# A change to a kernel

A Trainium2 kernel in raw Bass for eight cores. Each change is traced through the code before it is run; then its result is given, and at the end why.

## The inputs

From the reference program:

~~~python
kernel_name = 'mk_hybrid_d1_jaxref_1024_564f90'
~~~

The reference program's inputs, by name, type and shape, before any split over the cores:

~~~text
L0_attn_a_x: float32 [8, 4096, 1024]
L0_attn_a_Wq: float32 [2048, 1024]
L0_attn_a_Wkv_down: float32 [64, 1024]
L0_attn_a_Wk_up: float32 [2048, 64]
L0_attn_a_Wv_up: float32 [2048, 64]
L0_attn_a_Wo: float32 [1024, 2048]
L0_attn_b_q_w: float32 [1024, 1024]
L0_attn_b_q_b: float32 [1024]
L0_attn_b_k_w: float32 [1024, 1024]
L0_attn_b_k_b: float32 [1024]
L0_attn_b_v_w: float32 [1024, 1024]
L0_attn_b_v_b: float32 [1024]
L0_attn_b_out_w: float32 [1024, 1024]
L0_attn_b_out_b: float32 [1024]
L0_attn_b_proj: float32 [256, 64]
L0_attn_b_gamma: float32 [1024]
L0_attn_b_beta: float32 [1024]
L0_ffn_router_indices: int32 [2048, 2]
L0_ffn_routing_weights: float32 [2048, 8]
L0_ffn_gate_up_proj: float32 [8, 1024, 2048]
L0_ffn_gate_up_proj_bias: float32 [8, 2048]
L0_ffn_down_proj: float32 [8, 1024, 1024]
L0_ffn_down_proj_bias: float32 [8, 1024]
~~~

## The kernel

This version passes the check below. Parts that the changes do not touch are left out, as marked.

~~~python
import numpy as np
from contextlib import ExitStack
import concourse.bass as bass
import concourse.mybir as mybir
from concourse.bass_utils import run_bass_kernel_spmd
F32 = mybir.dt.float32
F16 = mybir.dt.float16
I32 = mybir.dt.int32
AX = mybir.AxisListType.X
AF = mybir.ActivationFunctionType
OP = mybir.AluOpType
NCORES = 8
T = 4096
D = 1024
NT = T // 128
A_HEADS = 8
B_HEADS = 16
LN2_EPS = 1e-6
# ... lines 19 to 24 stand in the diff
    rw = np.asarray(routing_weights)
    ntok, topk = ri.shape
    groups, rows, base, slot_of = [], [], 0, np.zeros((ntok, topk), dtype=np.int32)
    for e in range(N_EXP):
        toks = [(t, j) for t in range(ntok) for j in range(topk) if int(ri[t, j]) == e]
        parts = -(-len(toks) // MAXG)
        for q in range(parts):
            a, b = len(toks) * q // parts, len(toks) * (q + 1) // parts
            tile0, n = len(rows) // 128, b - a
            for i, (t, j) in enumerate(toks[a:b]):
# ... lines 35 to 39 left out
    GT = len(rows) // 128
# ... lines 41 to 44 left out
    return dict(GT=GT, groups=groups, idx=np.ascontiguousarray(np.concatenate([gidx, didx], axis=1)),
                wtok=np.ascontiguousarray(wtok))
def build_program(rt):
    nc = bass.Bass("TRN2", target_bir_lowering=False)
    GT, groups = rt["GT"], rt["groups"]
    din = lambda n, sh, dt=F32: nc.dram_tensor(n, sh, dt, kind="ExternalInput").ap()
# ... lines 51 to 56 left out
    qw = din("qw", [D, D]); kw = din("kw", [D, D]); vw = din("vw", [D, D]); ow = din("ow", [D, D])
# ... lines 58 to 61 left out
    W1p = din("W1p", [N_EXP, D, 2048])
    W2 = din("W2", [N_EXP, D, D])
    b1cols = din("b1cols", [128, 16 * N_EXP])
# ... lines 65 to 70 left out
    dsc = lambda n, sh, dt=F32: nc.dram_tensor(n, sh, dt, kind="Internal").ap()
# ... lines 72 to 74 left out
    W1c = dsc("W1c", [N_EXP * 1024, 2048], F16)
    W2c = dsc("W2c", [N_EXP * 1024, 1024], F16)
    Bc = dsc("Bc", [4 * 1024, 1024], F16)
    es = ExitStack()
    with es:
        A1 = es.enter_context(nc.sbuf_tensor("A1", [128, 32768], F16))
        A2 = es.enter_context(nc.sbuf_tensor("A2", [128, 24576], F16))
        A3 = es.enter_context(nc.sbuf_tensor("A3", [128, 40960], F16))
        id_sb = es.enter_context(nc.sbuf_tensor("id_sb", [128, 128], F16))
        tri_sb = es.enter_context(nc.sbuf_tensor("tri_sb", [128, 128], F16))
# ... lines 85 to 90 stand in the diff
        idxT = es.enter_context(nc.sbuf_tensor("idxT", [128, GT + 32], I32))
        wtk = es.enter_context(nc.sbuf_tensor("wtk", [128, 32], F32))
        st_a = es.enter_context(nc.sbuf_tensor("st_a", [128, 2 * 4 * 12], F32))
        mv_a = es.enter_context(nc.sbuf_tensor("mv_a", [128, 2 * 4 * 2], F32))
        rs_a = es.enter_context(nc.sbuf_tensor("rs_a", [128, 2 * 4 * 3], F32))
        scp = [es.enter_context(nc.psum_tensor(f"sc{i}", [128, 1024], F32)) for i in range(2)]
        pv = [es.enter_context(nc.psum_tensor(f"pv{i}", [128, 512], F32)) for i in range(4)]
        pb = [scp[0].ap()[:, 0:512], scp[0].ap()[:, 512:1024], scp[1].ap()[:, 0:512], scp[1].ap()[:, 512:1024],
              pv[0].ap(), pv[1].ap()]
        pt = [pv[2].ap().bitcast(F16), pv[3].ap().bitcast(F16)]
        def v1(ar, c0, cols):
            return ar.ap()[:, c0:c0 + cols]
        def vf(ar, c0, cols_f32):
            return ar.ap().bitcast(F32)[:, c0 // 2:c0 // 2 + cols_f32]
        XT = [[v1(A1, g * 4096 + kc * 512, 512) for kc in range(8)] for g in range(8)]
# ... lines 106 to 112 stand in the diff
        xb_n = [v1(A2, 18432 + i * 1024, 1024) for i in range(4)] + \
               [v1(A3, 36864 + i * 1024, 1024) for i in range(4)]
        xt_n = [vf(A3, i * 2048, 1024) for i in range(8)]
        wq_stage = [v1(A3, 16384 + i * 1024, 1024) for i in range(16)]
        wo_stage = [v1(A3, i * 2048, 2048) for i in range(8)]
        woT = [v1(A3, 16384 + i * 1024, 1024) for i in range(8)]
        xr_n = [vf(A1, i * 2048, 1024) for i in range(4)]
# ... lines 120 to 128 stand in the diff
        stf = [vf(A1, 24704 + j * 520, 260) for j in range(8)]
        st16b = [v1(A1, 28864 + j * 260, 260) for j in range(8)]
        st16r = [v1(A1, 30944 + i * 260, 260) for i in range(2)]
        att = [v1(A1, 31984, 512), v1(A4, 2048, 512)]
        MVB = vf(A1, 32496, 64)
        RSB = vf(A1, 32624, 32)
        bnI, bnO, bnR = [st_a.ap()[:, i:i + 12] for i in (0, 12, 24)]
        mvO, mvR = [st_a.ap()[:, i:i + 2] for i in (36, 38)]
        vvB, yyB, ttB = [st_a.ap()[:, i:i + 1] for i in (40, 41, 42)]
        vvP, yyP, ttP = [st_a.ap()[:, i:i + 2] for i in (44, 46, 48)]
        rsO, rsR = [st_a.ap()[:, i:i + 1] for i in (50, 51)]
# ... lines 140 to 156 left out
        xnB = [v1(A4, i * 1024, 1024) for i in range(2)]
# ... lines 158 to 165 left out
        ITT = [v1(A3, 10240, 5120), v1(A3, 32768, 5120)]
        dgS = [v1(A3, i * 1024, 1024) for i in range(8)]
        dsS = [v1(A1, 16384 + i * 1024, 1024) for i in range(4)]
        b1c = vf(A4, 2048, 128)
# ... lines 170 to 173 left out
        def S(name):
            if name not in sems:
                sems[name] = es.enter_context(nc.semaphore(name))
            return sems[name]
# ... lines 178 to 185 left out
        NPAIR = A_HEADS // 2
        NIT = NPAIR * 8
# ... lines 188 to 190 left out
        FILL = []
        for _it in range(NIT + 1):
# ... lines 193 to 195 left out
            if NPAIR <= _it < NIT - NPAIR:
                _f += [("q", _it // NPAIR + 1, _it % NPAIR)]
            if 1 <= _it <= 4:
                _f += [("m", _it - 1, _h) for _h in range(2)]
            if 4 <= _it < NIT:
                _f += [("o", _it - 4, _h) for _h in range(2)]
            if _it == NIT:
                _f += [("o", _i, _h) for _i in range(NT - 4, NT) for _h in range(2)]
            FILL.append(_f)
        FG = [x for f in FILL for x in f]
# ... lines 206 to 211 stand in the diff
            if n <= 16:
                return spread[16 - n:]
            return list(range(4, 8)) + list(range(NT - n + 4, NT)) if n > 20 else [4, 6, 8, 10] + list(range(12, n + 8))
        NSLOT = 64
        NCH = NSLOT + 8
        TAIL = NSLOT - 8
        def has_x(s):
            return s % 2 == 0 and (s + 10) // 2 < NT
# ... lines 220 to 243 left out
        BF_AT = {u: n for n, u in enumerate(BF)}
# ... lines 245 to 251 left out
        def dve_rsqrt(v, sem, m, vv, yy, tt):
            v.tensor_scalar(tt.bitcast(I32), vv.bitcast(I32), 1, None, OP.arith_shift_right).then_inc(S(sem), 1)
            v.wait_ge(S(sem), m + 1)
            v.tensor_scalar(yy.bitcast(I32), tt.bitcast(I32), -1, RSQRT_SEED, OP.mult, OP.add
                            ).then_inc(S(sem), 1)
            v.wait_ge(S(sem), m + 2)
            for r in range(3):
                v.tensor_tensor(tt, yy, yy, OP.mult).then_inc(S(sem), 1)
                v.wait_ge(S(sem), m + 3 * r + 3)
                v.scalar_tensor_tensor(tt, tt, -0.5, vv, OP.mult, OP.mult).then_inc(S(sem), 1)
                v.wait_ge(S(sem), m + 3 * r + 4)
# ... lines 263 to 281 stand in the diff
            return pb[n % 6]
        def pre_take(e, n):
            e.wait_ge(S("pre_pe"), n + 1)
            return pb[n % 6]
        def ptn_fill(t, u):
            if u >= 2:
                t.wait_ge(S("ptn_ev"), u - 1)
# ... lines 289 to 292 left out
        def gp_rows_ready(g, p):
            if p == 0:
                g.wait_ge(S("fil"), FG_AT[("q", NG - 1, NPAIR - 1)] + 1)
            for q in range(2):
                g.wait_ge(S(f"d_xn{q}"), 16 * 8 * (p + 1))
            if p == 1:
                g.wait_ge(S("b_v"), 2 * NT)
        def gp_rows_in(g, p, u0, u1):
            for u in range(u0, min(u1, GT)):
                if u >= NX:
                    g.wait_ge(S("f_tr"), p * GT + u - NX + 1)
                g.indirect_dma_start(xgS[u % NX], None, xnd, bass.IndirectOffsetOnAxis(idxT.ap()[:, u:u + 1], 0)
                                     ).then_inc(S(f"d_gx{u % NX}"), 16)
        def gp_rows_out(g, p):
            g.wait_ge(S("f_up"), (p + 1) * NJ)
            for q in range(4):
                g.wait_ge(S(f"d_ds{q}"), 16 * (p + 1) * n_of(q, 4, GT))
            for q in range(32):
                if q >= 8:
                    g.wait_ge(S("f_cb"), p * 16 + (q - 8) // 2 + 1)
                g.indirect_dma_start(dgS[q % 8], None, Dd,
                                     bass.IndirectOffsetOnAxis(idxT.ap()[:, GT + q:GT + q + 1], 0)
                                     ).then_inc(S(f"d_dg{q % 8}"), 16)
        def gp_program(g):
            g.dma_start(out=kvst[0:64, :], in_=Wkv).then_inc(S("d_kv"), 16)
            for dst, w in ((kust, Wku), (vust, Wvu)):
                g.dma_start(out=dst.rearrange("p (c w) -> p c w", c=16),
                            in_=w.rearrange("(c p) w -> c p w", p=128).transpose([1, 0, 2])
                            ).then_inc(S("d_kv"), 16)
            for c in range(16):
                g.dma_start(out=wq_stage[c], in_=Wq[c * 128:(c + 1) * 128, :]).then_inc(S("d_wq"), 16)
            g.wait_ge(S("xb"), NT)
# ... lines 325 to 351 stand in the diff
                                ).then_inc(S("p_nr"), 1)
                g.wait_ge(S("p_nr"), 12 * n + 1)
                for r in range(3):
                    g.tensor_tensor(tt, yy, yy, OP.mult).then_inc(S("p_nr"), 1)
                    g.wait_ge(S("p_nr"), 12 * n + 4 * r + 2)
                    g.tensor_tensor(tt, tt, vv, OP.mult).then_inc(S("p_nr"), 1)
                    g.wait_ge(S("p_nr"), 12 * n + 4 * r + 3)
                    g.tensor_scalar(tt, tt, -0.5, 1.5, OP.mult, OP.add).then_inc(S("p_nr"), 1)
                    g.wait_ge(S("p_nr"), 12 * n + 4 * r + 4)
# ... lines 361 to 366 stand in the diff
                g.wait_ge(S("b_rs"), i + 1)
                if i >= 2:
                    g.wait_ge(S("b_fin"), i - 1)
                g.tensor_scalar(r, x, MVB[:, 2 * i:2 * i + 1], RSB[:, i:i + 1], OP.subtract, OP.mult
                                ).then_inc(S("b_pa"), 1)
                g.wait_ge(S("b_pa"), i + 1)
# ... lines 373 to 379 stand in the diff
                    gp_rows_in(g, 1, 0, NX)
                if s % 2 == 1:
                    if s >= 7 and (s - 7) // 2 < NT:
                        prep((s - 7) // 2)
                    xin, xout = norms_of(s)
                    lanes = [i for i in range(2) if (xin, xout)[i] is not None]
# ... lines 386 to 388 left out
                    for i in lanes:
                        if i == 0:
                            g.wait_ge(S("b_agi"), xin + 1)
                            g.tensor_scalar(vvP[:, 0:1], MVB[:, 2 * xin + 1:2 * xin + 2], LN_EPS, None, OP.add
                                            ).then_inc(S("p_vv"), 1)
                        else:
                            g.wait_ge(S("b_ago"), xout + 1)
                            g.tensor_scalar(vvP[:, 1:2], mvO[:, 1:2], LN2_EPS, None, OP.add).then_inc(S("p_vv"), 1)
                        nv += 1
                    g.wait_ge(S("p_vv"), nv)
                    root(vvP[:, c0:c1], c0, c1, n)
                    n += 1
                    if xin is not None:
                        g.tensor_tensor(RSB[:, xin:xin + 1], yyP[:, 0:1], ttP[:, 0:1], OP.mult).then_inc(S("b_rs"), 1)
                    if xout is not None:
                        if xout > 0:
                            g.wait_ge(S("b_fin"), xout)
                        g.tensor_tensor(rsO, yyP[:, 1:2], ttP[:, 1:2], OP.mult).then_inc(S("b_ro"), 1)
                elif s >= 10 and (s - 10) // 2 < 16:
                    k = (s - 10) // 2
                    g.wait_ge(S("r_ag"), 16 + k + 1)
                    if n > 0 and norms_of(s - 1)[0] is not None:
                        g.wait_ge(S("b_rs"), norms_of(s - 1)[0] + 1)
                    g.tensor_scalar(vvP[:, 0:1], mvR[:, 1:2], LN_EPS, None, OP.add).then_inc(S("p_vv"), 1)
                    nv += 1
                    g.wait_ge(S("p_vv"), nv)
                    root(vvP[:, 0:1], 0, 1, n)
                    n += 1
                    g.wait_ge(S("r_xn"), 16 + k)
                    g.tensor_tensor(rsR, yyP[:, 0:1], ttP[:, 0:1], OP.mult).then_inc(S("r_rs"), 1)
            gp_rows_in(g, 1, NX, GT)
            gp_rows_out(g, 1)
        def sp_w1(s, p, g, q):
            sl, e = (g + 1) % 2, groups[g][0]
            s.wait_ge(S(f"d_cast{e % 2}"), 96 * (e // 2 + 1))
            if g >= 2:
                s.wait_ge(S("f_up"), p * NJ + 8 * (g - 1))
            s.dma_start(out=W1S[sl].rearrange("p (k w) -> p k w", k=8)[:, 2 * q:2 * q + 2, :],
                        in_=W1c.rearrange("(a p) w -> a p w", p=128)[
                            groups[g][0] * 8 + 2 * q:groups[g][0] * 8 + 2 * q + 2, :, :].transpose([1, 0, 2])
                        ).then_inc(S(f"d_w1{sl}"), 16)
        def sp_w2(s, p, g):
            e = groups[g][0]
            s.wait_ge(S(f"d_cast{e % 2}"), 96 * (e // 2 + 1))
# ... lines 433 to 465 left out
        def sp_ffn(s, p):
# ... lines 467 to 485 left out
            dst = xres if p == 0 else out
            for i in range(16):
                s.wait_ge(S("f_cb"), p * 16 + i + 1)
                s.dma_start(out=dst[i * 128:(i + 1) * 128, :], in_=xcS[i % 8]).then_inc(S(f"d_cs{i % 8}"), 16)
# ... lines 490 to 502 left out
        def sp_program(s):
            for dst, src in ((id_sb.ap()[:, :], identity), (tri_sb.ap()[:, :], trimask),
                             (qb8.ap()[:, :], qbcol), (kb8.ap()[:, :], kbcol), (idxT.ap()[:, :], idx_in),
                             (wtk.ap()[:, :], wtok_in)):
                s.dma_start(out=dst, in_=src).then_inc(S("d_const"), 16)
            s.dma_start(out=pstage, in_=proj4).then_inc(S("d_const"), 16)
            for i in range(NT):
# ... lines 510 to 512 left out
            s.wait_ge(S("pre_pe"), NPRE)
            for i in range(NT + 3):
                if i < NT:
                    if i >= 4:
# ... lines 517 to 534 stand in the diff
                    s.dma_start(out=xres[k * 128:(k + 1) * 128, :], in_=xr_n[k % 4]).then_inc(S(f"d_st{k % 4}"), 16)
                    if k < 16:
                        s.wait_ge(S("r_xn"), k + 1)
                        s.dma_start(out=xnd[k * 128:(k + 1) * 128, :], in_=xnB[k % 2]).then_inc(S(f"d_xn{k % 2}"), 16)
# ... lines 539 to 547 left out
            def xo_in(i):
                if i >= 3:
                    s.wait_ge(S(f"d_bst{i % 3}"), 16 * (i // 3))
                    if i - 3 < 16:
                        s.wait_ge(S("r_xn"), 16 + i - 2)
# ... lines 553 to 559 left out
            for sl in range(2, NCH + 1):
                if sl % 2 == 0:
# ... lines 562 to 564 left out
                    if k >= 0:
                        s.wait_ge(S("b_fin"), k + 1)
                        dst = xres if k < 16 else out
                        s.dma_start(out=dst[k * 128:(k + 1) * 128, :], in_=xoB[k % 3]).then_inc(S(f"d_bst{k % 3}"), 16)
                elif sl >= 11:
                    k = (sl - 11) // 2
                    if k < 16:
                        s.wait_ge(S("r_xn"), 16 + k + 1)
                        s.dma_start(out=xnd[k * 128:(k + 1) * 128, :], in_=xnB[1]).then_inc(S(f"d_xn{k % 2}"), 16)
# ... lines 574 to 579 left out
                if sl == NSLOT + 1:
                    s.wait_ge(S("b_tr"), NSLOT)
                    s.dma_start(out=b1c, in_=b1cols).then_inc(S("d_b1"), 16)
# ... lines 583 to 634 left out
        def pe_b_v(t, n):
            i, half = n // 2, n % 2
# ... lines 637 to 639 left out
            for kc in range(8):
                mm = t.matmul(bank, xt[:, kc * 512 + (i % 4) * 128:kc * 512 + (i % 4) * 128 + 128],
                              vwB[kc][:, half * 512:(half + 1) * 512], start=(kc == 0), stop=(kc == 7))
            mm.then_inc(S("b_v"), 1)
        def pe_b_qk(t, s, w):
# ... lines 645 to 647 left out
            for kc in range(8):
                mm = t.matmul(bank, (qwB, kwB)[w][kc][:, j * 128:(j + 1) * 128],
                              XTB[b % 2][:, kc * 512:(kc + 1) * 512], start=(kc == 0), stop=(kc == 7))
            mm.then_inc(S("b_qk"), 1)
        def pe_b_feat(t, s, f):
# ... lines 653 to 657 left out
            if f < 4:
# ... lines 659 to 662 left out
                for h in range(2):
                    mm = t.matmul(pair[:, h * 512:(h + 1) * 512], neghalf.ap()[h * 64:(h + 1) * 64, 0:128],
                                  sq[h * 64:(h + 1) * 64, :], start=False, stop=True)
            else:
                for tt in range(2):
# ... lines 668 to 672 left out
                    for h in range(2):
                        o = h * 512 + tt * 256
                        mm = t.matmul(pair[:, o:o + 256], sq[h * 64:(h + 1) * 64, c0:c0 + 128],
                                      neghalf.ap()[h * 64:(h + 1) * 64, :], start=False, stop=True)
            mm.then_inc(S("b_ft"), 1)
        def pe_b_at(t, s):
            t.wait_ge(S("b_exp"), 6 * s + 4)
            pair = b_pair(t, ("at", s))
            for c in range(4):
                for h in range(2):
                    for mc in range(2):
                        o = mc * 1024 + h * 512 + c * 128
                        mm = t.matmul(pair[:, (c * 2 + h) * 128:(c * 2 + h + 1) * 128], kpT[s % 2][:, o:o + 128],
                                      qpT[s % 2][:, o:o + 128], start=(mc == 0), stop=(mc == 1))
            mm.then_inc(S("b_at"), 1)
        def pe_b_ato(t, s):
            t.wait_ge(S("b_exp"), 6 * s + 4)
            bank = b_bank(t, ("t", s))
            for p in range(2):
                for h in range(2):
                    for mc in range(2):
                        o = mc * 1024 + h * 512 + p * 256
                        mm = t.matmul(bank[:, (p * 2 + h) * 128:(p * 2 + h + 1) * 128], kpT[s % 2][:, o:o + 128],
                                      qpT[s % 2][:, o + 128:o + 256], start=(mc == 0), stop=(mc == 1))
            mm.then_inc(S("b_tt"), 1)
        def pe_b_step(t, s, p):
# ... lines 699 to 701 left out
            if p == 0 or b < 7:
# ... lines 703 to 705 left out
                for h in range(2):
                    for mc in range(2):
                        for c in (2 * p, 2 * p + 1):
                            v0 = c * 1040 + (2 * j + h) * 65
                            o = h * 1024 + c * 256 + mc * 128
                            mm = t.matmul(pv[3].ap()[:, (h * 2 + mc) * 65:(h * 2 + mc + 1) * 65],
# ... lines 712 to 726 left out
            for c in (2 * p, 2 * p + 1):
                for h in range(2):
# ... lines 729 to 737 left out
                    for i, (lhs, rhs) in enumerate(parts):
                        mm = t.matmul(pv[2].ap()[:, o:o + 65], lhs, rhs, start=(i == 0), stop=(i == len(parts) - 1))
# ... lines 740 to 746 left out
        def pe_b_out(t, n):
            i, half = n // 2, n % 2
# ... lines 749 to 751 left out
            for j in range(8):
                o = j * 512 + (i % 4) * 128
                mm = t.matmul(bank, aTB[b % 2][:, o:o + 128], owB[j][:, half * 512:(half + 1) * 512],
# ... lines 755 to 766 left out
        def pe_ffn(t, p):
            for g, (e, tile0, tiles, n, base) in enumerate(groups):
# ... lines 769 to 771 left out
                for j in range(8):
# ... lines 773 to 775 left out
                    for half in range(2):
                        if q > 0:
                            t.wait_ge(S(("f_g", "f_u")[half]), q)
                        for k in range(8):
                            for wi in range(2):
                                c0 = k * 2048 + j * 256 + half * 128
                                mm = t.matmul(scp[half].ap()[:, wi * 512:wi * 512 + w], W1S[sl][:, c0:c0 + 128],
# ... lines 783 to 791 left out
                for tt in range(tiles):
                    m = min(128, n - tt * 128)
                    for half in range(2):
# ... lines 795 to 797 left out
                        for k in range(8):
                            mm = t.matmul(pv[half].ap()[0:m, :], ITT[g % 2][:, k * 640 + tt * 128:k * 640 + tt * 128 + m],
# ... lines 800 to 802 left out
        def pe_b(t):
# ... lines 804 to 815 left out
            for half in range(2):
                bank = b_bank(t, ("b", half))
                for kc in range(8):
                    mm = t.matmul(bank, vbx[:, kc * 128:(kc + 1) * 128], owB[kc][:, half * 512:(half + 1) * 512],
# ... lines 820 to 861 left out
        def pe_program(t):
# ... lines 863 to 881 left out
            def latent(g, n):
                t.wait_ge(S("ptn_ev"), rows_before(g))
                bank = pre_fill(t, n)
                for kc in range(8):
                    mm = t.matmul(bank, wkv2[:, kc * 128:(kc + 1) * 128], XT[g][kc],
                                  start=(kc == 0), stop=(kc == 7))
                mm.then_inc(S("pre_pe"), 1)
            def latent_rows(g, u):
                t.wait_ge(S("pre_a"), g + 1 if g < 4 else g + 1 + 8 + 2 * NPAIR)
                bank = ptn_fill(t, u)
                for q in range(4):
                    kt = g * 4 + q
# ... lines 894 to 896 left out
            for g in range(NG + 2):
# ... lines 898 to 905 left out
                if g == 4:
                    t.wait_ge(S("d_wq"), 256)
                    for kc in range(8):
                        bank = pre_fill(t, n)
                        for h in range(A_HEADS):
                            for m in range(2):
                                mm = t.matmul(bank[:, h * 64:(h + 1) * 64],
# ... lines 913 to 915 left out
                        mm.then_inc(S("pre_pe"), 1)
                        n += 1
                    t.wait_ge(S("pre_a"), 4 + 8)
                    for qb in range(2):
                        for j in range(NPAIR):
                            bank = pre_fill(t, n)
                            for kc in range(8):
                                mm = t.matmul(bank, GTh[kc][:, j * 128:(j + 1) * 128], XT[qb][kc],
                                              start=(kc == 0), stop=(kc == 7))
# ... lines 925 to 931 stand in the diff
                j, qb = it % NPAIR, it // NPAIR
                if x >= 2:
                    t.wait_ge(S("exp"), x - 1)
                if kt == 0 and qb > 1:
                    t.wait_ge(S("fil_ev"), FG_AT[("q", qb, j)] + 1)
                for hh in range(2):
                    r0 = hh * 64
                    mm = t.matmul(scp[x % 2].ap()[:, hh * 512:(hh + 1) * 512],
                                  latT2[r0:r0 + 64, kt * 128:(kt + 1) * 128],
                                  qab[qb % 2][j][r0:r0 + 64, :], start=True, stop=True)
                mm.then_inc(S("score"), 1)
            def piece(group, i):
# ... lines 944 to 948 left out
                if kind == "q":
                    mm = t.matmul(bank, GTh[i][:, b * 128:(b + 1) * 128], XT[a][i], start=(i == 0), stop=(i == 7))
                elif kind == "w":
                    t.wait_ge(S("d_wo"), 128)
                    for rr in range(8):
                        mm = t.transpose(bank.bitcast(F16)[:, rr * 128:(rr + 1) * 128],
                                         wo_stage[rr][:, a * 128:(a + 1) * 128], id_sb.ap())
                elif kind == "m":
                    hh, m = i // 2, i % 2
                    c = (a * 2 + hh) * 2 + m
                    if i == 0:
                        t.wait_ge(S("fil_ev"), FG_AT[("w", 4 * a + 3, 0)] + 1)
                    mm = t.matmul(bank[hh * 64:(hh + 1) * 64, :], vust[:, c * 64:(c + 1) * 64],
                                  woT[c % 8][:, b * 512:(b + 1) * 512], start=(m == 0), stop=(m == 1))
# ... lines 963 to 974 stand in the diff
                todo = [(x, i) for x in FILL[it] for i in range(PIECES[x[0]])]
                at = fill_at(it)
                for kt in range(NT):
                    x = it * NT + kt
# ... lines 979 to 997 stand in the diff
            for group in FILL[NIT]:
                for i in range(PIECES[group[0]]):
                    piece(group, i)
# ... lines 1001 to 1005 left out
        def act_ffn(a, p):
            def rows_in(g):
                if g >= 2:
                    a.wait_ge(S("f_up"), p * NJ + 8 * (g - 1))
                for tt in range(groups[g][2]):
                    u = groups[g][1] + tt
                    a.wait_ge(S("f_tr"), p * GT + u + 1)
# ... lines 1013 to 1036 left out
        def act_b_v(a, n):
            i, half = n // 2, n % 2
# ... lines 1039 to 1043 left out
            a.copy(vB[b % 2].rearrange("p (t h w) -> p t h w", t=4, w=65)[:, i % 4, half * 8:half * 8 + 8, 0:64],
                   pv[BG_AT[("v", n)] % 2].ap().rearrange("p (h w) -> p h w", w=64)).then_inc(S("b_vev"), 1)
# ... lines 1046 to 1050 left out
        def act_b_exp(a, s, f):
# ... lines 1052 to 1057 left out
            src = scp[BF_AT[("f", 6 * s + f)] % 2].ap()
            if f < 4:
                dst = (qpT if f < 2 else kpT)[s % 2][:, (f % 2) * 1024:(f % 2 + 1) * 1024]
            else:
                dst = kpN[s % 2].rearrange("p (h x) -> p h x", h=2)[:, :, (f - 4) * 512:(f - 3) * 512]
                src = src.rearrange("p (h x) -> p h x", h=2)
# ... lines 1064 to 1069 left out
        def act_b_state(a, s, p):
# ... lines 1071 to 1074 left out
            if p == 1:
                a.wait_ge(S("b_num"), 2 * s + 1)
                dst = st16b[j]
            else:
                if s >= 2:
                    a.wait_ge(S("b_num"), 2 * s - 2)
                dst = st16r[s % 2]
# ... lines 1082 to 1131 left out
        def act_program(a):
# ... lines 1133 to 1137 left out
            cp.then_inc(S("ptn_ev"), 1)
            u += 1
            def roots(g):
                a.wait_ge(S("n_rcp"), g + 1)
                o = (g % 2) * 12
                a.activation(rs_a.ap()[:, o + 8:o + 12], rs_a.ap()[:, o + 4:o + 8], AF.Sqrt
                             ).then_inc(S("n_rstd"), 1)
            def rows_in(g, u):
                for q in range(4):
                    bank = ptn_take(a, u)
                    a.copy(v1(A1, g * 4096, 4096).rearrange("p (c w) -> p c w", c=8)[:, :, q * 128:(q + 1) * 128],
                           bank.rearrange("p (c w) -> p c w", c=8)).then_inc(S("ptn_ev"), 1)
                    u += 1
                return u
            def take(n, dst):
                bank = pre_take(a, n)
                a.copy(dst, bank).then_inc(S("pre_a"), 1)
            roots(0)
            roots(1)
            for g in range(NG + 2):
                if g < NG:
                    u = rows_in(g, u)
                if 1 <= g < NG - 1:
                    roots(g + 1)
                if 1 <= g <= NG:
                    take(n, latT2[:, (g - 1) * 512:g * 512])
# ... lines 1164 to 1171 stand in the diff
                        take(n, GTh[kc])
                        n += 1
                    for qb in range(2):
                        for j in range(NPAIR):
                            take(n, qab[qb][j])
# ... lines 1177 to 1185 stand in the diff
        def dve_ffn(v, p):
            v.wait_ge(S("d_b1"), 16 * (p + 1))
            for g, (e, tile0, tiles, n, base) in enumerate(groups):
                w = (n + 1) // 2
                if g >= 2:
                    v.wait_ge(S("f_dn"), p * ND + 2 * (groups[g - 2][1] + groups[g - 2][2]))
                for j in range(9):
                    q = p * NJ + 8 * g + j
                    if j < 8:
# ... lines 1195 to 1198 left out
                        v.tensor_scalar(gS[q % 2][:, 0:2 * w].rearrange("p (x w) -> p x w", x=2),
                                        scp[0].ap().rearrange("p (x w) -> p x w", x=2)[:, :, 0:w],
                                        b1c[:, bg:bg + 1], 7.0, OP.add, OP.min).then_inc(S("f_g"), 1)
                        v.wait_ge(S("f_up"), q + 1)
                        v.tensor_scalar(uS[q % 2][:, 0:2 * w].rearrange("p (x w) -> p x w", x=2),
                                        scp[1].ap().rearrange("p (x w) -> p x w", x=2)[:, :, 0:w],
                                        b1c[:, bu:bu + 1], 7.0, OP.add, OP.min).then_inc(S("f_u"), 1)
                    if j > 0:
                        v.wait_ge(S("f_s"), q)
                        z = sS[(q - 1) % 2][:, 0:2 * w]
                        v.tensor_tensor(z, gS[(q - 1) % 2][:, 0:2 * w], z, OP.mult).then_inc(S("f_t"), 1)
                    if j < 8:
                        y = uS[q % 2][:, 0:2 * w]
                        v.wait_ge(S("f_u"), q + 1)
                        v.tensor_scalar(y, y, -7.0, 1.0, OP.max, OP.add).then_inc(S("f_c"), 1)
                    if j > 0:
                        v.wait_ge(S("f_t"), q)
                        v.wait_ge(S("f_c"), q)
                        v.tensor_tensor(ITT[g % 2][:, (j - 1) * 640:(j - 1) * 640 + 2 * w], uS[(q - 1) % 2][:, 0:2 * w],
                                        z, OP.mult).then_inc(S("f_i"), 1)
# ... lines 1219 to 1221 left out
                for tt in range(tiles):
                    u, m = tile0 + tt, min(128, n - tt * 128)
                    if u >= 4:
                        v.wait_ge(S(f"d_ds{u % 4}"), 16 * (p * n_of(u % 4, 4, GT) + u // 4))
                    for half in range(2):
                        v.wait_ge(S("f_dn"), p * ND + 2 * u + half + 1)
                        v.tensor_tensor(dsS[u % 4][0:m, half * 512:(half + 1) * 512], pv[half].ap()[0:m, :],
                                        b2S[g % 2][0:m, half * 512:(half + 1) * 512], OP.add).then_inc(S("f_dev"), 1)
# ... lines 1230 to 1239 left out
        def dve_b_stats(v, src, bn, mv, sem, ag, n):
            for half in range(2):
                op = v.bn_stats(bn[:, half * 6:half * 6 + 6], src[:, half * 512:(half + 1) * 512])
            op.then_inc(S(sem), 1)
            v.wait_ge(S(sem), n)
            v.bn_aggr(mv, bn).then_inc(S(ag), 1)
# ... lines 1246 to 1283 left out
            v.tensor_scalar(xnB[1], xoB[i % 3], mvR[:, 0:1], rsR, OP.subtract, OP.mult).then_inc(S("r_xn"), 1)
# ... lines 1285 to 1318 left out
        def dve_b_res(v, n):
            i, half = n // 2, n % 2
# ... lines 1321 to 1324 left out
        def dve_b_slot(v, s):
            live, proj, odd = s < NSLOT, s + 2 < NSLOT, s % 2 == 1
            tile, rows = norms_of(s - (1 - s % 2))
            done = (s - 10) // 2 if not odd and 10 <= s <= NCH else None
            if s == 0:
                tile, rows = None, None
# ... lines 1331 to 1358 left out
        def dve_b(v):
# ... lines 1360 to 1375 left out
            for half in range(2):
                v.wait_ge(S("b_ob"), half + 1)
                o = obrf[:, half * 512:(half + 1) * 512]
                v.tensor_tensor(o, pv[BG_AT[("b", half)] % 2].ap(), o, OP.add).then_inc(S("b_obf"), 1)
# ... lines 1380 to 1383 left out
        def dve_program(v):
            v.wait_ge(S("d_const"), 112)
            v.tensor_copy(projT2.ap()[:, :], pstage).then_inc(S("pre"), 1)
            v.memset(neghalf.ap()[:, :], -0.5).then_inc(S("pre"), 1)
# ... lines 1388 to 1396 stand in the diff
                for q in range(4):
                    for half in range(2):
                        c0 = (o * 4 + q) * 12 + half * 6
                        op = v.bn_stats(st_a.ap()[:, c0:c0 + 6],
                                        xt_n[(g * 4 + q) % 8][:, half * 512:(half + 1) * 512])
# ... lines 1402 to 1414 left out
            def norm(g):
# ... lines 1416 to 1419 left out
                for q in range(4):
                    x = (g * 4 + q) % 8
                    v.tensor_scalar(xb_n[x], xt_n[x], mv_a.ap()[:, o * 8 + q * 2:o * 8 + q * 2 + 1],
                                    rs_a.ap()[:, o * 12 + 8 + q:o * 12 + 9 + q], OP.subtract, OP.mult
                                    ).then_inc(S("xb"), 1)
            stats(0)
            stats(1)
            norm(0)
            norm(1)
# ... lines 1429 to 1456 stand in the diff
                bank = pv[2 + n % 2].ap()
                v.wait_ge(S("fil"), n + 1)
                if kind == "q":
                    v.tensor_copy(qab[a % 2][b], bank).then_inc(S("fil_ev"), 1)
                elif kind == "w":
                    v.tensor_copy(woT[a % 8], bank.bitcast(F16)).then_inc(S("fil_ev"), 1)
                elif kind == "m":
                    v.tensor_copy(MP[a][:, b * 512:(b + 1) * 512], bank).then_inc(S("fil_ev"), 1)
                else:
                    x = xr_n[a % 4][:, b * 512:(b + 1) * 512]
# ... lines 1467 to 1484 stand in the diff
        with nc.Block() as blk:
            blk.gpsimd(gp_program)
            blk.sync(sp_program)
            blk.tensor(pe_program)
            blk.scalar(act_program)
            blk.vector(dve_program)
        return nc, es
# ... lines 1492 to 1524 left out
def kernel(**inputs):
    rt, cm = prep_inputs(inputs)
    nc, es = build_program(rt)
# ... lines 1528 to 1536 left out
~~~

## The check

Each version is built for the chip and then run in the instruction-level simulator with its race detector on. The run must end, and the outputs must be finite and agree with the reference within bounds. A version can fail by a data race, a semaphore race, a deadlock, NaN or inf, wrong values, a read of memory that it has not written, or a refusal by the build. The simulator fills memory that was never written with NaN and refuses most reads of bytes that still belong to an earlier tile. The race detector takes semaphore waits and drains, with what follows from them, as order. Queue order serves between TensorE's matmuls and transposes, except in the row-tile case below; on another engine it does not order a compute instruction's write after an earlier compute instruction's read, whatever the distance. It also counts as data races, when nothing orders them, two engines on one PSUM bank and 32-partition quadrant, reads included; two matmuls from different row tiles of one tiling mode into one bank and quadrant; and two Pool instructions in which different Q7 cores both read or both write the same 16 partitions, the cores being counted from each operand's start partition. A wait on an engine's compute instruction covers its earlier compute instructions. Most reads of SBUF or PSUM bytes last written under another tensor's name are refused, padding included.

## Change 1, to the kernel above

~~~diff
--- before.py
+++ after.py
@@ -19,6 +19,7 @@
 LN_EPS = 1e-5
 RSQRT_SEED = 0x5F3759DF
 N_EXP = 8
+EXP_SHIFT = -1.3862943611198906
 MAXG = 640
 def build_routing(router_indices, routing_weights):
     ri = np.asarray(router_indices)
@@ -85,6 +86,7 @@
         A4 = es.enter_context(nc.sbuf_tensor("A4", [128, 6656], F16))
         projT2 = es.enter_context(nc.sbuf_tensor("projT2", [128, 256], F16))
         neghalf = es.enter_context(nc.sbuf_tensor("neghalf", [128, 256], F16))
+        ones = es.enter_context(nc.sbuf_tensor("ones", [128, 64], F16))
         qb8 = es.enter_context(nc.sbuf_tensor("qb8", [128, 8], F32))
         kb8 = es.enter_context(nc.sbuf_tensor("kb8", [128, 8], F32))
         vbc = es.enter_context(nc.sbuf_tensor("vbc", [128, 8], F32))
@@ -106,7 +108,7 @@
         GTh = [v1(A2, c * 512, 512) for c in range(8)]
         MP = [v1(A2, 4096 + c * 1024, 1024) for c in range(4)]
         wkv2 = v1(A2, 8192, 1024)
-        latN = v1(A2, 9216, 6144)
+        latN = v1(A2, 9216, 2048)
         kust = v1(A2, 15360, 1024)
         vust = v1(A2, 16384, 1024)
         kvst = v1(A2, 17408, 1024)
@@ -120,9 +122,12 @@
         qab = [[v1(A4, 2560 + i * 2048 + j * 512, 512) for j in range(4)] for i in range(2)]
         aoT = [[v1(A2, 17408 + i * 2048 + j * 512, 512) for j in range(4)] for i in range(2)]
         latT2 = v1(A3, 32768, 4096)
-        expS = [v1(A3, 36864 + i * 1024, 1024) for i in range(4)] + [v1(A2, 21504 + i * 1024, 1024) for i in range(2)]
-        rec = vf(A3, 24576, 512)
-        raw = [vf(A3, 25600 + i * 1024, 512) for i in range(2)]
+        expS = [v1(A3, 36864 + i * 1024, 1024) for i in range(4)] + [v1(A2, 21504 + i * 1024, 1024) for i in range(2)] + \
+               [v1(A2, 11264 + i * 1024, 1024) for i in range(2)]
+        NXP = len(expS)
+        sumS = [v1(A2, 13312 + i * 1024, 1024) for i in range(2)]
+        raw = vf(A2, 8192, 512)
+        rec = vf(A2, 15360, 512)
         XTB = [v1(A1, i * 4096, 4096) for i in range(2)]
         vB = [v1(A1, 8192 + i * 4160, 4160) for i in range(2)]
         aTB = [v1(A1, 16512 + i * 4096, 4096) for i in range(2)]
@@ -206,6 +211,13 @@
         FG_AT = {x: n for n, x in enumerate(FG)}
         NFG = len(FG)
         PIECES = {"q": 8, "w": 1, "m": 4, "o": 4}
+        NDEN = NT // 4
+        def adds_with(x):
+            return 3 * (x // 4) + max(1, x % 4)
+        def den_at(it, kt):
+            if kt in (1, 3):
+                return it * NDEN - 2 + kt // 2 if it > 0 else None
+            return it * NDEN + (kt - 9) // 4 if kt >= 9 and kt % 4 == 1 else None
         def fill_at(it):
             n = sum(PIECES[x[0]] for x in FILL[it])
             spread = [kt for kt in range(6, 30) if kt % 3]
@@ -263,19 +275,6 @@
                 if r < 2:
                     v.scalar_tensor_tensor(yy, tt, 1.5, yy, OP.add, OP.mult).then_inc(S(sem), 1)
                     v.wait_ge(S(sem), m + 3 * r + 5)
-        def dve_ln_rows(v, n, src, dst):
-            for half in range(2):
-                op = v.bn_stats(bnR[:, half * 6:half * 6 + 6], src[:, half * 512:(half + 1) * 512])
-            op.then_inc(S("r_bn"), 1)
-            v.wait_ge(S("r_bn"), n + 1)
-            v.bn_aggr(mvR, bnR).then_inc(S("r_ag"), 1)
-            v.wait_ge(S("r_ag"), n + 1)
-            v.tensor_scalar(vvB, mvR[:, 1:2], LN_EPS, None, OP.add).then_inc(S("r_vv"), 1)
-            v.wait_ge(S("r_vv"), n + 1)
-            dve_rsqrt(v, "r_nr", 10 * n, vvB, yyB, ttB)
-            v.scalar_tensor_tensor(rsR, ttB, 1.5, yyB, OP.add, OP.mult).then_inc(S("r_rs"), 1)
-            v.wait_ge(S("r_rs"), n + 1)
-            v.tensor_scalar(dst, src, mvR[:, 0:1], rsR, OP.subtract, OP.mult).then_inc(S("r_xn"), 1)
         def pre_fill(t, n):
             if n >= 6:
                 t.wait_ge(S("pre_a"), n - 5)
@@ -325,27 +324,6 @@
             for c in range(8):
                 g.dma_start(out=wo_stage[c], in_=Wo[c * 128:(c + 1) * 128, :]).then_inc(S("d_wo"), 16)
             g.wait_ge(S("d_wo"), 128)
-            n = 0
-            for e in range(N_EXP):
-                if e >= 2:
-                    g.wait_ge(S(f"d_cast{e % 2}"), 96 * (e // 2))
-                for dst, src, parts in ((W1c, W1p, 4), (W2c, W2, 2)):
-                    rows = D // parts
-                    for q in range(parts):
-                        if n > 0:
-                            g.wait_ge(S("pv2"), 7 * n)
-                        n += 1
-                        g.dma_start(out=dst[e * D + q * rows:e * D + (q + 1) * rows, :],
-                                    in_=src[e, q * rows:(q + 1) * rows, :]).then_inc(S(f"d_cast{e % 2}"), 16)
-            for i, w in enumerate((qw, kw, vw, ow)):
-                for q in range(2):
-                    g.wait_ge(S("pv2"), 7 * n)
-                    n += 1
-                    g.dma_start(out=Bc[i * D + q * 512:i * D + (q + 1) * 512, :], in_=w[q * 512:(q + 1) * 512, :]
-                                ).then_inc(S("d_castb"), 16)
-            gp_rows_ready(g, 0)
-            gp_rows_in(g, 0, 0, GT)
-            gp_rows_out(g, 0)
             def root(vv, c0, c1, n):
                 yy, tt = yyP[:, c0:c1], ttP[:, c0:c1]
                 g.tensor_scalar(yy.bitcast(I32), vv.bitcast(I32), -0.5, float(RSQRT_SEED), OP.mult, OP.add
@@ -361,6 +339,38 @@
                     if r < 2:
                         g.tensor_tensor(yy, yy, tt, OP.mult).then_inc(S("p_nr"), 1)
                         g.wait_ge(S("p_nr"), 12 * n + 4 * r + 5)
+            def rows_root(i):
+                g.wait_ge(S("r_ag"), i + 1)
+                g.tensor_scalar(vvP[:, 0:1], mvR[:, 1:2], LN_EPS, None, OP.add).then_inc(S("p_vv"), 1)
+                g.wait_ge(S("p_vv"), i + 1)
+                root(vvP[:, 0:1], 0, 1, i)
+                if i > 0:
+                    g.wait_ge(S("r_xn"), i)
+                g.tensor_tensor(rsR, yyP[:, 0:1], ttP[:, 0:1], OP.mult).then_inc(S("r_rs"), 1)
+            n, rows = 0, 0
+            for e in range(N_EXP):
+                if e >= 2:
+                    g.wait_ge(S(f"d_cast{e % 2}"), 96 * (e // 2))
+                for dst, src, parts in ((W1c, W1p, 4), (W2c, W2, 2)):
+                    rows = D // parts
+                    for q in range(parts):
+                        while rows < 16 and NT * (rows + 5) + 15 < 14 * n:
+                            rows_root(rows)
+                            rows += 1
+                        if n > 0:
+                            g.wait_ge(S("pv2"), 7 * n)
+                        n += 1
+                        g.dma_start(out=dst[e * D + q * rows:e * D + (q + 1) * rows, :],
+                                    in_=src[e, q * rows:(q + 1) * rows, :]).then_inc(S(f"d_cast{e % 2}"), 16)
+            for i, w in enumerate((qw, kw, vw, ow)):
+                for q in range(2):
+                    g.wait_ge(S("pv2"), 7 * n)
+                    n += 1
+                    g.dma_start(out=Bc[i * D + q * 512:i * D + (q + 1) * 512, :], in_=w[q * 512:(q + 1) * 512, :]
+                                ).then_inc(S("d_castb"), 16)
+            gp_rows_ready(g, 0)
+            gp_rows_in(g, 0, 0, GT)
+            gp_rows_out(g, 0)
             def prep(i):
                 x, r = xoB[i % 3], RB[i % 2]
                 g.wait_ge(S(f"d_bo{i % 3}"), 16 * (i // 3 + 1))
@@ -373,7 +383,7 @@
                 g.tensor_tensor(r, r, obrf, OP.add).then_inc(S("b_pb"), 1)
                 g.tensor_tensor(x, x, btrf, OP.add).then_inc(S("b_pr"), 1)
             g.wait_ge(S("b_obf"), 2)
-            n, nv = 0, 0
+            n, nv = 16, 16
             for s in range(1, NCH + 1):
                 if s == 58:
                     gp_rows_ready(g, 1)
@@ -517,18 +527,15 @@
                         s.wait_ge(S(f"d_st{i % 4}"), 16 * (i // 4))
                     s.dma_start(out=xr_n[i % 4], in_=x_in[i * 128:(i + 1) * 128, :]).then_inc(S(f"d_x3{i % 4}"), 16)
                 if i == 24:
-                    for q in range(2):
+                    for q in range(4):
                         sp_w1(s, 0, 0, q)
                     if NGRP > 1:
                         for q in range(2, 4):
                             sp_w1(s, 0, 1, q)
+                    s.dma_start(out=b1c, in_=b1cols).then_inc(S("d_b1"), 16)
                 if i == 31:
-                    s.wait_ge(S("pv2"), NIT * (NT // 2))
+                    s.wait_ge(S("ao"), NIT)
                     sp_w2(s, 0, 0)
-                    s.wait_ge(S("ao"), 2 * NIT)
-                    for q in range(2, 4):
-                        sp_w1(s, 0, 0, q)
-                    s.dma_start(out=b1c, in_=b1cols).then_inc(S("d_b1"), 16)
                 if i >= 3:
                     k = i - 3
                     s.wait_ge(S("fil_ev"), FG_AT[("o", k, 1)] + 1)
@@ -925,7 +932,7 @@
                             mm.then_inc(S("pre_pe"), 1)
                             n += 1
             t.wait_ge(S("ptn_ev"), u)
-            t.wait_ge(S("ones_a"), 2)
+            t.wait_ge(S("ones_a"), 1)
             t.wait_ge(S("pre_a"), NPRE)
             def scores(x):
                 it, kt = x // NT, x % NT
@@ -963,12 +970,28 @@
                 else:
                     qb = a // 4
                     if i == 0:
-                        t.wait_ge(S("ao"), 2 * NPAIR * (qb + 1))
+                        t.wait_ge(S("ao"), NPAIR * (qb + 1))
                         t.wait_ge(S("fil_ev"), FG_AT[("m", NPAIR - 1, 1)] + 1)
                     mm = t.matmul(bank, aoT[qb % 2][i][:, (a % 4) * 128:(a % 4 + 1) * 128],
                                   MP[i][:, b * 512:(b + 1) * 512], start=(i == 0), stop=(i == NPAIR - 1))
                 if i == PIECES[kind] - 1:
                     mm.then_inc(S("fil"), 1)
+            def weighted(x):
+                kt, ex = x % NT, expS[x % NXP]
+                for hh in range(2):
+                    mm = t.matmul(pv[0].ap()[hh * 64:(hh + 1) * 64, :], latN[:, kt * 64:(kt + 1) * 64],
+                                  ex[:, hh * 512:(hh + 1) * 512], start=(kt == 0), stop=(kt == NT - 1))
+                if kt % 2 == 1:
+                    mm.then_inc(S("pv2"), 1)
+            def denominators(n):
+                it, i = n // NDEN, n % NDEN
+                t.wait_ge(S("es"), 3 * (n + 1))
+                if i == 0 and it > 0:
+                    t.wait_ge(S("a_rcp"), it)
+                for hh in range(2):
+                    mm = t.matmul(pv[1].ap()[hh * 64:(hh + 1) * 64, :], ones.ap(),
+                                  sumS[n % 2][:, hh * 512:(hh + 1) * 512], start=(i == 0), stop=(i == NDEN - 1))
+                mm.then_inc(S("den"), 1)
             scores(0)
             scores(1)
             for it in range(NIT):
@@ -979,19 +1002,17 @@
                     if x + 2 < NIT * NT:
                         scores(x + 2)
                     t.wait_ge(S("exp"), x + 1)
-                    ex = expS[x % 6]
-                    if kt == 0 and it >= 1:
-                        t.wait_ge(S("raw0"), it)
-                    t.matmul(pv[0].ap(), latN[:, kt * 192 + 64:kt * 192 + 192], ex[:, 0:512],
-                             start=(kt == 0), stop=(kt == NT - 1))
-                    if kt == 0 and it >= 1:
-                        t.wait_ge(S("raw1"), it)
-                    mm = t.matmul(pv[1].ap(), latN[:, kt * 192:kt * 192 + 128], ex[:, 512:1024],
-                                  start=(kt == 0), stop=(kt == NT - 1))
-                    if kt % 2 == 1:
-                        mm.then_inc(S("pv2"), 1)
+                    if kt == 1 and it > 0:
+                        t.wait_ge(S("raw"), it)
+                        weighted(x - 1)
+                    if kt > 0 or it == 0:
+                        weighted(x)
+                    if den_at(it, kt) is not None:
+                        denominators(den_at(it, kt))
                     if kt in at:
                         piece(*todo[at.index(kt)])
+            for n in range(2):
+                denominators(NIT * NDEN - 2 + n)
             t.wait_ge(S("fil_ev"), FG_AT[("o", NT - 4, 0)])
             pe_ffn_rows_in(t, 0, 0)
             t.wait_ge(S("f_tev"), groups[0][2])
@@ -1164,8 +1185,7 @@
                     n += 1
                 if g >= 2:
                     bank = ptn_take(a, u)
-                    a.copy(latN.rearrange("p (t w) -> p t w", w=192)[:, (g - 2) * 4:(g - 1) * 4, 64:128],
-                           bank[:, 0:256].rearrange("p (q w) -> p q w", q=4)).then_inc(S("ptn_ev"), 1)
+                    a.copy(latN[:, (g - 2) * 256:(g - 1) * 256], bank[:, 0:256]).then_inc(S("ptn_ev"), 1)
                     u += 1
                 if g == 4:
                     for kc in range(8):
@@ -1177,9 +1197,10 @@
                             n += 1
             for x in range(NIT * NT):
                 a.wait_ge(S("score"), x + 1)
-                if x >= 6:
-                    a.wait_ge(S("pv2"), (x - 6) // 2 + 1)
-                a.activation(expS[x % 6], scp[x % 2].ap(), AF.Exp, scale=0.0625).then_inc(S("exp"), 1)
+                if x >= NXP:
+                    a.wait_ge(S("pv2"), (x - NXP) // 2 + 1)
+                    a.wait_ge(S("es"), adds_with(x - NXP))
+                a.activation(expS[x % NXP], scp[x % 2].ap(), AF.Exp, bias=EXP_SHIFT, scale=0.0625).then_inc(S("exp"), 1)
             act_ffn(a, 0)
             act_b(a)
             act_ffn(a, 1)
@@ -1388,9 +1409,7 @@
             v.tensor_scalar_mul(qb8.ap()[:, :], qb8.ap()[:, :], 0.125).then_inc(S("pre"), 1)
             v.tensor_scalar_mul(kb8.ap()[:, :], kb8.ap()[:, :], 0.125).then_inc(S("pre"), 1)
             v.wait_ge(S("pre"), 4)
-            lN = latN.rearrange("p (t w) -> p t w", w=192)
-            v.memset(lN[:, :, 0:64], 1.0).then_inc(S("ones_a"), 1)
-            v.memset(lN[:, :, 128:192], 1.0).then_inc(S("ones_a"), 1)
+            v.memset(ones.ap()[:, :], 1.0).then_inc(S("ones_a"), 1)
             def stats(g):
                 o = g % 2
                 v.wait_ge(S(f"d_xg{o}"), 64 * (g // 2 + 1))
@@ -1429,28 +1448,36 @@
             for g in range(2, NG):
                 stats(g)
                 norm(g)
+            def add(x):
+                r = sumS[(x // 4) % 2]
+                v.wait_ge(S("exp"), x + 1)
+                if x % 4 == 1:
+                    if x // 4 >= 2:
+                        v.wait_ge(S("den"), x // 4 - 1)
+                    v.tensor_tensor(r, expS[(x - 1) % NXP], expS[x % NXP], OP.add).then_inc(S("es"), 1)
+                else:
+                    v.wait_ge(S("es"), adds_with(x) - 1)
+                    v.tensor_tensor(r, r, expS[x % NXP], OP.add).then_inc(S("es"), 1)
             def pv_out(it):
                 v.wait_ge(S("pv2"), (it + 1) * (NT // 2))
-                if it > 0:
-                    v.wait_ge(S("ao"), 2 * it)
-                v.tensor_copy(raw[0], pv[0].ap()).then_inc(S("raw0"), 1)
-                v.tensor_copy(raw[1], pv[1].ap()).then_inc(S("raw1"), 1)
+                v.tensor_copy(raw, pv[0].ap()).then_inc(S("raw"), 1)
+            def roots(it):
+                v.wait_ge(S("den"), (it + 1) * NDEN)
+                v.reciprocal(rec, pv[1].ap()).then_inc(S("a_rcp"), 1)
             def divide(it):
                 j, qb = it % NPAIR, it // NPAIR
-                v.wait_ge(S("raw0"), it + 1)
-                v.reciprocal(rec[0:64, :], raw[0][64:128, :]).then_inc(S("a_rcp"), 1)
-                v.wait_ge(S("raw1"), it + 1)
-                v.reciprocal(rec[64:128, :], raw[1][0:64, :]).then_inc(S("a_rcp"), 1)
-                v.wait_ge(S("a_rcp"), 2 * (it + 1))
-                for hh in range(2):
-                    r0 = hh * 64
-                    v.tensor_tensor(aoT[qb % 2][j][r0:r0 + 64, :], raw[hh][r0:r0 + 64, :],
-                                    rec[r0:r0 + 64, :], OP.mult).then_inc(S("ao"), 1)
-            def ln_rows(i):
+                v.wait_ge(S("raw"), it + 1)
+                v.wait_ge(S("a_rcp"), it + 1)
+                v.tensor_tensor(aoT[qb % 2][j], raw, rec, OP.mult).then_inc(S("ao"), 1)
+            def rows_stats(i):
                 v.wait_ge(S("fil_ev"), FG_AT[("o", i, 1)] + 1)
+                dve_b_stats(v, xr_n[i % 4], bnR, mvR, "r_bn", "r_ag", i + 1)
+            def rows_norm(i):
+                v.wait_ge(S("r_rs"), i + 1)
                 if i >= 2:
                     v.wait_ge(S(f"d_xn{i % 2}"), 16 * (i // 2))
-                dve_ln_rows(v, i, xr_n[i % 4], xnB[i % 2])
+                v.tensor_scalar(xnB[i % 2], xr_n[i % 4], mvR[:, 0:1], rsR, OP.subtract, OP.mult
+                                ).then_inc(S("r_xn"), 1)
             def group_out(group):
                 kind, a, b = group
                 n = FG_AT[group]
@@ -1467,18 +1494,28 @@
                     v.wait_ge(S(f"d_x3{a % 4}"), 16 * (a // 4 + 1))
                     v.tensor_tensor(x, bank, x, OP.add).then_inc(S("fil_ev"), 1)
             for it in range(NIT + 1):
-                if it > 0:
-                    pv_out(it - 1)
+                at, ends, n = fill_at(it) if it < NIT else [], {}, 0
                 for group in FILL[it]:
-                    if group[0] == "w":
+                    n += PIECES[group[0]]
+                    if it < NIT:
+                        ends.setdefault(at[n - 1] + 1, []).append(group)
+                for kt in range(NT + 1):
+                    if it < NIT and kt < NT and kt % 4:
+                        add(it * NT + kt)
+                    if kt == 0 and it > 0:
+                        pv_out(it - 1)
+                    if kt == 4 and it > 0:
+                        roots(it - 1)
+                    if kt == 7 and it > 0:
+                        divide(it - 1)
+                    if kt == 14 and 0 <= it - 5 < 16:
+                        rows_stats(it - 5)
+                    if kt == 26 and 0 <= it - 5 < 16:
+                        rows_norm(it - 5)
+                    for group in ends.get(kt, []):
                         group_out(group)
-                if it > 0:
-                    divide(it - 1)
-                if 0 <= it - 5 < 16:
-                    ln_rows(it - 5)
-                for group in FILL[it]:
-                    if group[0] != "w":
-                        group_out(group)
+            for group in FILL[NIT]:
+                group_out(group)
             dve_ffn(v, 0)
             dve_b(v)
             dve_ffn(v, 1)
~~~

### Trace

1. Hunks, in diff order.
- `EXP_SHIFT` constant.
- `ones` SBUF tensor [128,64] F16.
- `latN` shrinks from 6144 to 2048 columns of A2.
- `expS` grows to eight slots (A2 11264..13312); `sumS` A2 13312..15360; `raw` A2 8192..9216; `rec` A2 15360..16384.
- `NDEN`=8, `adds_with`, `den_at` are new.
- `dve_ln_rows` is removed.
- gpsimd: `root` moves up, `rows_root` is new, and the cast loop gets a `while`; later `n, nv = 16, 16`.
- sync: W1 quarter loads and `b1c` move to i == 24; `ao` waits are halved.
- PE: `weighted` and `denominators` on pv[0] and pv[1]; semaphores `raw`, `a_rcp`, `es`, `den`, `pv2`.
- Act: `latN` copy, exp waits and bias.
- DVE: memset of `ones`, then `add`, `pv_out`, `roots`, `divide`, `rows_stats`, `rows_norm`, with a new schedule per kt.

2. Space. `ones` adds 128 bytes per partition. The other new names are views into A2. `latN` 9216..11264, the exp slots to 13312, `sumS` to 15360 and `rec` to 16384 do not overlap. `raw` lies on `wkv2` and `rec` on `kust`. `wkv2` serves `latent`, before the loop; the printed `kust` load feeds work at g == 4, whose matmul lines are partly left out. The first write of either view comes in `it` = 1, after PE reached the loop behind `t.wait_ge(S("pre_a"), NPRE)`. Closed.

3. Do the adds count correctly? For x = 1, `adds_with` is 1; x = 2 waits for es 1; x = 3 waits for es 2; group 0 ends at es 3. `denominators(0)` waits for `3 * (n + 1)` = 3. For x = 185 (group 46), the first add gives es 139 and `adds_with(185)` = 138 + 1 = 139. Act overwriting the slot of x = 8 waits for `adds_with(0)` = 1, which is the add that reads slots 0 and 1, plus pv2 1. Rewriting `sumS` at group 2 waits for den 1, the reader of group 0. These counts close.

4. Is every denominator issued once? At it = 0, kt = 9, 13, ..., 29 give n = 0..5. At it = 1, kt = 1 gives 8 - 2 + 0 = 6 and kt = 3 gives 7; `roots(0)` waits for den 8. At the end n = NIT*8 - 2 and the next are issued after the loop. Closed.

5. PSUM. pv[0] and pv[1] each receive two 64-partition halves with start at kt == 0 or i == 0. The Trainium skill's PSUM page says a first matmul clears bits in its bank only over the quadrants it writes, so the halves do not clear each other. `weighted` at kt 0 is delayed to kt 1 behind `raw` >= it, and pv[1] restarts behind `a_rcp` >= it. `pv_out(0)` waits for pv2 16, `roots` for den 8. No reader meets a matmul there.

6. Is `raw` overwritten before `divide` has read it? `divide(it-1)` runs at kt 7; adds from kt 9 onward wait on es values of adds issued after it, and a wait on an engine's instruction covers earlier ones, so `pv_out(it)` is ordered. The same holds for `rec`.

7. The bias: `bias=EXP_SHIFT` is a float on an Exp. The ScalarE page allows an immediate or a per-partition pointer operand. How the builder handles this float is not printed; no finding. A constant shift cancels between numerator and denominator.

8. Now the row norm handshake. DVE, at it = 5, kt = 14: `rows_stats(0)` raises r_ag to 1. At it = 5, kt = 26: `rows_norm(0)` does `v.wait_ge(S("r_rs"), i + 1)`, that is r_rs >= 1. The DVE increment of r_rs went away with `dve_ln_rows`. The remaining printed increments are in `rows_root` and in the late slot loop's `then_inc(S("r_rs"), 1)`, which follows all casts, `gp_rows_out(g, 0)` and `g.wait_ge(S("b_obf"), 2)`. So row 0 depends on `rows_root(0)` being emitted in the cast loop.

9. Does the cast loop emit it? `n, rows = 0, 0` sets the counter. Then for e = 0, W1c: `rows = D // parts` rebinds the same local name to 1024 // 4 = 256. The test `while rows < 16 and ...` is 256 < 16, false. For W2c, `rows = D // parts` = 512, false again. Every pass of `for dst, src, parts` rebinds before the test, for all eight e. If the counter had survived, rows 0 would have been emitted when 32*5 + 15 = 175 < 14*n, at n = 13, and row 15 at n = 47 (655 < 658). With the rebinding no `rows_root` call is emitted at all. `rows_root` has no other caller in the printed code, and the whole of this gpsimd stretch is printed.

10. Consequence. DVE stands at r_rs >= 1 after add(186). PE continues to it = 6, kt = 1 at most, where it needs `raw` 6 from `pv_out(5)`, which sits behind the stalled wait on DVE. By then weighted has reached x = 191, so pv2 is at most 96. Pool needs 7*13 = 91 for n = 13, passes, then needs 7*14 = 98, and stops. Act runs out of es or score. Sync waits for `fil_ev` and `r_xn`. Even if Pool got through, `gp_rows_ready` waits for `d_xn`, which requires r_xn from DVE. Nothing can raise r_rs.

11. Other places. `n, nv = 16, 16` assumes sixteen roots, so p_vv and p_nr would be short as well, but that code is never reached. Sync moves `sp_w1(s, 0, 0, q)` for q = 2, 3 ahead of the `ao` wait; the layout of W1S is in left-out lines, so this cannot be judged. `sp_w2` waits for `ao` NIT, matching one increment per divide. That step is beyond the stall.

12. Weighing. The missing `rows_root` calls are certain on every schedule and freeze DVE in the sixth iteration. Races found before that point: none. The remaining doubt is the float bias at build time, with nothing printed against it. The forecast is a hang: DVE waiting on r_rs, with PE, Act, Pool and sync waiting behind it.

Verdict before the run: it deadlocks (chance of passing: 3 in 100).

### Result

The version deadlocked.

~~~text
DeadlockException: Deadlock detected!
simulate(): machine quiescent with 5 timeline(s) still parked — deadlock:
  Core 0: DVE waits for PL, PL waits for PE, PE waits for DVE.
  Core 0: DVE is stuck at I-38350 (EventSemaphore, just before kernel.py:1479): r_rs (Sem146) is 0 and must be >= 1. PL I-578 (TensorTensor, kernel.py:428) would add 1, but comes 475 instructions after I-103, where PL is stuck; 15 more instructions would add to it.
  Core 0: PL is stuck at I-103 (EventSemaphore, just before kernel.py:363): pv2 (Sem105) is 96 and must be >= 98. PE I-5651 (Matmult, kernel.py:982) would add 1, but comes 4 instructions after I-5647, where PE is stuck; 415 more instructions would add to it.
  Core 0: PE is stuck at I-5647 (EventSemaphore, just before kernel.py:982): raw (Sem211) is 5 and must be >= 6. DVE I-38368 (TensorCopy, kernel.py:1463) would add 1, but comes 18 instructions after I-38350, where DVE is stuck; 26 more instructions would add to it.
  Core 0: SP is stuck at I-2474 (EventSemaphore, just before kernel.py:545): r_xn (Sem145) is 0 and must be >= 1. DVE I-38351 (TensorScalarPtr, kernel.py:1479) would add 1, but comes 1 instruction after I-38350, where DVE is stuck; 31 more instructions would add to it.
  Core 0: ACT is stuck at I-31187 (EventSemaphore, just before kernel.py:1203): es (Sem209) is 140 and must be >= 141. DVE I-38354 (TensorTensor, kernel.py:1460) would add 1, but comes 4 instructions after I-38350, where DVE is stuck; 627 more instructions would add to it.
~~~

## Trying a fix

Steps 8 to 10 found this fault. The message's r_rs 0 of 1, pv2 96 of 98 and raw 5 of 6 are their missing `rows_root(0)`, rebound `rows`, and PE held behind DVE; es 140 of 141 is ACT's wait on the same stalled DVE.

~~~diff
--- before.py
+++ after.py
@@ -353,5 +353,5 @@
                     g.wait_ge(S(f"d_cast{e % 2}"), 96 * (e // 2))
                 for dst, src, parts in ((W1c, W1p, 4), (W2c, W2, 2)):
-                    rows = D // parts
+                    step = D // parts
                     for q in range(parts):
                         while rows < 16 and NT * (rows + 5) + 15 < 14 * n:
@@ -361,6 +361,6 @@
                             g.wait_ge(S("pv2"), 7 * n)
                         n += 1
-                        g.dma_start(out=dst[e * D + q * rows:e * D + (q + 1) * rows, :],
-                                    in_=src[e, q * rows:(q + 1) * rows, :]).then_inc(S(f"d_cast{e % 2}"), 16)
+                        g.dma_start(out=dst[e * D + q * step:e * D + (q + 1) * step, :],
+                                    in_=src[e, q * step:(q + 1) * step, :]).then_inc(S(f"d_cast{e % 2}"), 16)
             for i, w in enumerate((qw, kw, vw, ow)):
                 for q in range(2):
~~~

With `step` for the slice height, `rows` survives and all sixteen roots are emitted, the last at n = 47 (655 < 658), matching `n, nv = 16, 16`. Before `rows_root(0)` Pool needs only pv2 84, reached before DVE's wait. Later r_xn, p_vv and p_nr counts close. The risk is a hidden fault after the sixth iteration: the earlier `sp_w1` and `b1c` loads, whose buffers rest partly on left-out lines. Passing is likely. Chance of passing: 84 in 100.

The patched version passed the check.

The run confirms that with `step` for the slice height the roots come out and the program ends with correct outputs; the patched version was not run on a chip. The patch cures the fault and adds no order beyond what the change meant, so nothing of it is given up. No other printed place shows the slip. The early `sp_w1` and `b1c` loads passed with the rest, but no run tested them alone.

## Why change 1 failed

The deciding rule comes from the code: a Python name rebound while the kernel is generated can leave a semaphore wait without a reachable increment. Before the change `dve_ln_rows` raised `r_rs` on DVE itself, and the name `rows` only sliced the casts. A chip would hang too, since the Trainium skill's page "Debugging Trainium Hangs" names unsatisfiable semaphore waits as a cause of hangs.

The trace in hindsight. The forecast of a hang was right, and steps 8 to 10 decided it.

Step 6 is false in "adds from kt 9 onward wait on es": the kt 9 add has x % 4 == 1 and waits on `exp` and `den`; the first `es` wait after `divide` is at kt 10. The order it argued still holds.

The result settles step 10's "Act runs out of es or score": it is `es`. It also settles step 7's open float bias, as the program built and ran. Step 11's shortfall in `p_vv` and `p_nr` follows from the same name and is absent in the patched version; the W1S move rested on left-out lines, and the patched version keeps it and passes.

To carry over. When a change adds a counter that decides which instructions a generator loop emits, check that no line inside that loop gives its name a value for another purpose, and count the emitted increments against the waits that replace a removed block.
